# A change to a kernel

A Trainium2 kernel in Tile. Each change is traced through the code before it is run; then its result is given, and at the end why.

## The kernel

This version passes the check below. Parts that the changes do not touch are left out, as marked.

~~~python
from contextlib import ExitStack
import numpy as np
import concourse.bass as bass
import concourse.tile as tile
from concourse import mybir
from concourse._compat import with_exitstack
from concourse.masks import make_causal_mask, make_identity, make_lower_triangular
F32 = mybir.dt.float32
I32 = mybir.dt.int32
AF = mybir.ActivationFunctionType
ALU = mybir.AluOpType
AX = mybir.AxisListType
PSUM = bass.MemoryType.PSUM
P = 128
B = 8
C = 256
KC = C // P
N = 1024
HF = 512
IMG = 32
# ... lines 21 to 29 stand in the diff
        self.psC = ctx.enter_context(tc.tile_pool(name="psC", bufs=1, space=PSUM))
# ... lines 31 to 39 stand in the diff
        nc.gpsimd.memset(self.ones, 1.0 / C)
        self.eps5 = self.constant(1e-5, "eps5")
        self.eps6 = self.constant(1e-6, "eps6")
    def constant(self, value, name):
        t = self.const.tile([P, 1], F32, name=name)
        self.nc.gpsimd.memset(t, value)
        return t
    def bankA(self, name="pa"):
        return self.psA.tile([P, N], F32, tag="A", name=name)
    def bankB(self, name="pb"):
        return self.psB.tile([P, HF], F32, tag="B", name=name)
    def bankC(self, name="pc"):
        return self.psC.tile([P, N], F32, tag="C", name=name)
    def load(self, pool, name, rearr=None, eng=None, **kw):
        src = self.dram[name]
        if rearr:
            src = src.rearrange(rearr, **kw)
        t = pool.tile(list(src.shape), F32, tag=f"w_{name}", name=f"w_{name}")
        (eng or self.nc.sync).dma_start(out=t, in_=src)
        return t
    def linear(self, ps, w, src, m, cols, k=KC):
        for i in range(k):
            self.nc.tensor.matmul(
                ps, lhsT=w[:, i, m], rhs=src[:, i, cols], start=(i == 0), stop=(i == k - 1)
            )
    def channel_mean(self, src):
        ps = self.bankB("stat")
        for k in range(KC):
            self.nc.tensor.matmul(
                ps, lhsT=self.ones, rhs=src[:, k, :], start=(k == 0), stop=(k == KC - 1)
            )
        return ps
    def rsqrt(self, out, in_, eps):
        self.nc.scalar.activation(out, in_, AF.Ln, bias=eps)
        self.nc.scalar.activation(out, out, AF.Exp, scale=-0.5)
    def layer_norm(self, dst, src, tmp, eps, affine=None):
        nc = self.nc
        for h in range(N // HF):
            cols = bass.ts(h, HF)
            mean = self.channel_mean(src[:, :, cols])
            xc = tmp.tile([P, KC, HF], F32, tag="ln_xc", name="ln_xc")
            for k in range(KC):
                nc.vector.tensor_tensor(xc[:, k, :], src[:, k, cols], mean, ALU.subtract)
            nc.scalar.activation(dst[:, :, cols], xc, AF.Square)
            var = self.channel_mean(dst[:, :, cols])
            r = tmp.tile([P, HF], F32, tag="ln_r", name="ln_r")
            self.rsqrt(r, var, eps)
            for k in range(KC):
                if affine is None:
                    nc.gpsimd.tensor_tensor(dst[:, k, cols], xc[:, k, :], r, ALU.mult)
                else:
                    g, b = affine
                    nc.vector.scalar_tensor_tensor(
                        dst[:, k, cols], xc[:, k, :], g(k), r, ALU.mult, ALU.mult
                    )
                    nc.gpsimd.tensor_scalar(
                        dst[:, k, cols], dst[:, k, cols], b(k), None, ALU.add
                    )
    def rms_norm(self, dst, src, tmp, w, b, eps):
        nc = self.nc
        for h in range(N // HF):
            cols = bass.ts(h, HF)
            nc.scalar.activation(dst[:, :, cols], src[:, :, cols], AF.Square)
            ms = self.channel_mean(dst[:, :, cols])
            r = tmp.tile([P, HF], F32, tag="ln_r", name="ln_r")
            self.rsqrt(r, ms, eps)
            for k in range(KC):
                nc.vector.scalar_tensor_tensor(
                    dst[:, k, cols], src[:, k, cols], w(k), r, ALU.mult, ALU.mult
                )
                nc.gpsimd.tensor_scalar(dst[:, k, cols], dst[:, k, cols], b(k), None, ALU.add)
def img(ap):
    return ap.rearrange("p (h w) -> p h w", w=IMG)
def depthwise(nc, out, src, taps, bias=None):
    for t in range(9):
        win = src[:, t // 3 : t // 3 + IMG, t % 3 : t % 3 + IMG]
        if t == 0:
            nc.scalar.activation(
                out, win, AF.Identity, scale=taps(t), bias=0.0 if bias is None else bias
            )
        else:
            nc.vector.scalar_tensor_tensor(out, win, taps(t), out, ALU.mult, ALU.add)
def layer0(net):
    tc, nc = net.tc, net.nc
    NH = 4
    SCALE = 32 ** (-0.5)
    with ExitStack() as ctx:
        wp = ctx.enter_context(tc.tile_pool(name="l0w", bufs=1))
        vec = net.load(wp, "l0_vec")
        nb = 10
        g, bb, m, v = (vec[:, i * nb : (i + 1) * nb] for i in range(4))
        o0 = 4 * nb
        n1w, n1b, n2w, n2b, gm1, gm2 = (
            (lambda k, i=i: vec[:, o0 + 2 * i + k : o0 + 2 * i + k + 1]) for i in range(6)
        )
        pe_taps = vec[:, o0 + 12 : o0 + 30].rearrange("p (k t) -> p k t", t=9)
        dw_taps = vec[:, o0 + 30 : o0 + 102].rearrange("p (k t) -> p k t", t=9)
        wq = net.load(wp, "l0_wq", "(k p) o -> p k o", p=P)
        wkk = net.load(wp, "l0_wk", "(k p) o -> p k o", p=P)
        wv = net.load(wp, "l0_wv", "(k p) o -> p k o", p=P)
        wproj = net.load(wp, "l0_wproj", "(k p) o -> p k o", p=P)
        wpi = net.load(wp, "l0_wpi", "(k p) o -> p k o", p=P, eng=nc.scalar)
        wpo = net.load(wp, "l0_wpo", "(k p) o -> p k o", p=P, eng=nc.scalar)
        fwd = net.load(wp, "l0_fwd", eng=nc.scalar)
        inv = net.load(wp, "l0_inv", eng=nc.scalar)
        with tc.tile_pool(name="l0i", bufs=1) as ini:
            fsel = net.load(ini, "l0_fsel")
            fftp = net.load(ini, "l0_fftp")
            gam2 = net.load(ini, "l0_gam2")
            st = wp.tile([P, 2 * nb], F32, name="bn_st")
            s, t = st[:, :nb], st[:, nb:]
            net.rsqrt(s, v, net.eps5)
            nc.vector.tensor_tensor(s, s, g, ALU.mult)
# ... lines 153 to 157 left out
            pw = wp.tile([P, KC, 9], F32, name="pe_w")
            for k in range(KC):
                nc.vector.tensor_scalar(pw[:, k, :], pe_taps[:, k, :], s[:, 6 + k : 7 + k], None, ALU.mult)
            gain = wp.tile([P, C], F32, name="gain")
# ... lines 162 to 164 left out
        wk = ctx.enter_context(tc.tile_pool(name="l0", bufs=1))
        dbl = ctx.enter_context(tc.tile_pool(name="l0d", bufs=2))
        def sc(i):
            return s[:, i : i + 1]
        def sh(i):
            return t[:, i : i + 1]
        vpad = wk.tile([P, KC, PAD, PAD], F32, name="vpad")
        nc.gpsimd.memset(vpad.rearrange("p k h w -> p (k h w)"), 0.0)
        va = wk.tile([P, N // P, 6, 64], F32, name="va")
        nc.gpsimd.memset(va.rearrange("p t h d -> p (t h d)"), 1.0)
        hpads = [wk.tile([P, PAD, PAD], F32, tag=f"hpad{i}", name=f"hpad{i}") for i in range(2)]
        for hp in hpads:
            nc.gpsimd.memset(hp.rearrange("p h w -> p (h w)"), 0.0)
        def attention(b):
            x = net.x[b]
            xn = wk.tile([P, KC, N], F32, tag="xn", name="xn")
# ... lines 181 to 184 left out
            for i, (w, dst) in enumerate(((wq, q), (wkk, k), (wv, None))):
                for c in range(KC):
# ... lines 187 to 190 left out
                    if dst is None:
                        nc.vector.tensor_scalar(o[:, c, :], ps, sc(j), sh(j), ALU.mult, ALU.add)
                        nc.scalar.activation(
                            vpad[:, c, 1 : 1 + IMG, 1 : 1 + IMG], img(ps), AF.Identity,
                            scale=sc(j), bias=sh(j),
# ... lines 196 to 235 left out
            for h in range(NH):
# ... lines 237 to 256 left out
                rr = wk.tile([P, N], F32, tag="rr", name="rr")
# ... lines 258 to 269 left out
        def ffn(b):
            x = net.x[b]
            xn = wk.tile([P, KC, N], F32, tag="xn2", name="xn2")
            net.rms_norm(xn, x, dbl, n2w, n2b, net.eps6)
            hg = wk.tile([P, 4, 4, 2, P], F32, tag="hg", name="hg")
            for i in range(4):
                accs = []
                for j, c in enumerate((i, 4 + i)):
                    hp = hpads[j]
# ... lines 279 to 286 left out
                for pc in range(2):
                    a0, a1 = (
# ... lines 289 to 294 left out
            for pr in range(4):
                for pc in range(2):
# ... lines 297 to 314 left out
                    for c in range(KC):
                        xt = img(x[:, c, :])[:, tok[0], tok[1]]
# ... lines 317 to 322 left out
def layer1(net):
    tc, nc = net.tc, net.nc
    D = 64
    nc.scalar.preload_act_table_set("natural_log_exp_and_others")
    with ExitStack() as ctx:
        wp = ctx.enter_context(tc.tile_pool(name="l1w", bufs=1))
        wk = ctx.enter_context(tc.tile_pool(name="l1", bufs=1))
        dbl = ctx.enter_context(tc.tile_pool(name="l1d", bufs=2))
        tri = ctx.enter_context(tc.tile_pool(name="l1t", bufs=3))
        vec = net.load(wp, "l1_vec")
# ... lines 333 to 346 left out
        def group_norm(ps, n, gsel, g, b):
            st = dbl.tile([P, 2, 6], F32, tag="gn_st", name="gn_st")
# ... lines 349 to 366 left out
        def sample(b):
# ... lines 368 to 371 left out
            scale, shift = group_norm(ps, D, gsel1, col(0, D), col(1, D))
# ... lines 373 to 377 left out
            for h in range(2):
                po = net.bankB("off")
                for t in range(9):
                    dy, dx = t // 3, t % 3
# ... lines 382 to 418 left out
            for h in range(2):
                cols = bass.ts(h, HF)
                nc.vector.tensor_tensor(s[:, cols], acc[h * D : (h + 1) * D, :HF], xd[:, cols], ALU.add)
            for k in range(KC):
# ... lines 423 to 428 left out
                scale, shift = group_norm(ps, P, gsel3, col(2 + k), col(4 + k))
# ... lines 430 to 434 left out
def layer2_attention(net):
    tc, nc = net.tc, net.nc
    NT = N // P
    nc.scalar.preload_act_table_set("natural_log_exp_and_others")
    with ExitStack() as ctx:
        wp = ctx.enter_context(tc.tile_pool(name="l2w", bufs=1))
        wk = ctx.enter_context(tc.tile_pool(name="l2", bufs=1))
        dbl = ctx.enter_context(tc.tile_pool(name="l2d", bufs=2))
        vec = net.load(wp, "l2_vec")
        wq, wkk, wv = (net.load(wp, f"l2_w{n}", "(k p) o -> p k o", p=P) for n in "qkv")
# ... lines 445 to 454 left out
        after = wp.tile([P, NT, NT], F32, name="after")
# ... lines 456 to 464 left out
        def sample(b):
            x = net.x[b]
            xn = wk.tile([P, KC, N], F32, tag="xn", name="xn")
# ... lines 468 to 486 left out
            pr = wk.tile([P, off[NT]], F32, tag="pr", name="pr")
            nm = dbl.tile([P, NT], F32, tag="nm", name="nm")
            sums = dbl.tile([P, NT], F32, tag="sums", name="sums")
            for i in range(NT):
# ... lines 491 to 502 left out
                nc.scalar.activation(
                    pr[:, off[i] : off[i + 1]], ps[:, :n], AF.Exp, scale=1.0 / 16, bias=m,
                    accum_out=sums[:, i : i + 1],
# ... lines 506 to 521 left out
            for g in range(2):
# ... lines 523 to 539 left out
                cols = bass.ts(g, HF)
# ... lines 541 to 564 left out
def layer2_ffn(net):
    tc, nc = net.tc, net.nc
    NT = N // P
    H = 1024
    PICKED = N // 2 - 1
    with ExitStack() as ctx:
        wp = ctx.enter_context(tc.tile_pool(name="l2fw", bufs=1))
        dbl = ctx.enter_context(tc.tile_pool(name="l2fd", bufs=2))
        vec = net.load(wp, "l2f_vec")
# ... lines 574 to 578 left out
        def sample(b):
            x = net.x[b]
            xn = dbl.tile([P, KC, N], F32, tag="xn", name="xn")
# ... lines 582 to 594 left out
            cnt = dbl.tile([P, 3, NT], F32, tag="cnt", name="cnt")
            nc.vector.memset(cnt[:, 1, 0:1], 0.0)
            junk = dbl.tile([P, N], F32, tag="junk", name="junk")
            for t in range(NT):
                w = wcol[:, t : t + 1]
                nc.vector.tensor_scalar(junk, wrow, w, None, ALU.is_gt, ALU.add, accum_out=cnt[:, 0, t : t + 1])
                if t:
                    nc.vector.tensor_scalar(
                        junk[:, : t * P], wrow[:, : t * P], w, None, ALU.is_equal, ALU.add,
                        accum_out=cnt[:, 1, t : t + 1],
                    )
                nc.vector.scalar_tensor_tensor(
                    junk[:, :P], wrow[:, bass.ts(t, P)], w, earlier, ALU.is_equal, ALU.mult,
                    accum_out=cnt[:, 2, t : t + 1],
# ... lines 609 to 621 left out
            for h in range(2):
                cols = bass.ts(h, HF)
# ... lines 624 to 636 left out
def layer3_attention(net):
    tc, nc = net.tc, net.nc
    NT = N // P
    SCALE = 32 ** (-0.5)
    nc.scalar.preload_act_table_set("natural_log_exp_and_others")
    with ExitStack() as ctx:
        wp = ctx.enter_context(tc.tile_pool(name="l3w", bufs=1))
        wk = ctx.enter_context(tc.tile_pool(name="l3", bufs=1))
        dbl = ctx.enter_context(tc.tile_pool(name="l3d", bufs=2))
        tri = ctx.enter_context(tc.tile_pool(name="l3t", bufs=4))
        vec = net.load(wp, "l3_vec")
        wq, wkk, wv = (net.load(wp, f"l3_w{n}", "(k p) o -> p k o", p=P) for n in "qkv")
# ... lines 649 to 653 left out
        vas = [wk.tile([P, NT, 4, 3, 32], F32, tag=f"va{i}", name=f"va{i}") for i in range(2)]
        for va in vas:
            nc.gpsimd.memset(va.rearrange("p t g j d -> p (t g j d)"), 1.0)
        def sample(b):
            x = net.x[b]
            xn = wk.tile([P, KC, N], F32, tag="xn", name="xn")
# ... lines 660 to 668 left out
            va = vas[b % 2]
# ... lines 670 to 676 left out
            for g in range(4):
                acc = net.bankC("av")
                for kt in range(NT):
                    for j in range(2):
# ... lines 681 to 683 left out
                        for hh in range(2):
                            nc.tensor.matmul(
                                ps[:, bass.ts(hh, HF)],
                                lhsT=k[r : r + 32, c, bass.ts(kt, P)],
# ... lines 688 to 691 left out
                        nc.scalar.activation(e, ps, AF.Square, scale=SCALE, bias=five)
                        lhsT = va[:, kt, g].rearrange("p j d -> p (j d)")[:, 32 * j : 32 * j + 64]
                        for hh in range(2):
                            nc.tensor.matmul(
                                acc[64 * j : 64 * j + 64, bass.ts(hh, HF)], lhsT=lhsT, rhs=e[:, bass.ts(hh, HF)],
                                start=(kt == 0), stop=(kt == NT - 1),
                            )
                for j in range(2):
                    h = 2 * g + j
                    c, r = h // 4, 32 * (h % 4)
                    me = slice(r, r + 32)
                    num = acc[96 * j : 96 * j + 32]
                    den = acc[32 + 32 * j : 64 + 32 * j]
                    rr = wk.tile([P, N], F32, tag="rr", name="rr")
                    nc.scalar.activation(rr[me], den, AF.Ln)
                    nc.scalar.activation(rr[me], rr[me], AF.Exp, scale=-1.0)
                    nc.vector.tensor_tensor(o[me, c, :], num, rr[me], ALU.mult)
            for c in range(KC):
                nc.gpsimd.tensor_scalar(o[:, c, :], o[:, c, :], bv(c), None, ALU.add)
            for c in range(KC):
                for h in range(2):
                    cols = bass.ts(h, HF)
                    ps = net.bankB("proj")
                    net.linear(ps, wo, o, bass.ts(c, P), cols)
                    nc.vector.scalar_tensor_tensor(x[:, c, cols], ps, bo(c), x[:, c, cols], ALU.add, ALU.add)
        for b in range(B):
            sample(b)
def layer3_experts(net):
    tc, nc = net.tc, net.nc
    NT = N // P
    E = 8
    with ExitStack() as ctx:
        wp = ctx.enter_context(tc.tile_pool(name="l3fw", bufs=1))
        dbl = ctx.enter_context(tc.tile_pool(name="l3fd", bufs=2))
        vec = net.load(wp, "l3f_vec")
        wr = net.load(wp, "l3f_wr", "(k p) o -> p k o", p=P)
        sel = net.load(wp, "l3f_sel")
        before = net.load(wp, "l3f_before")
        b2 = net.load(wp, "l3f_b2")
        w1 = net.load(wp, "l3f_w1", "e (k p) o -> p e k o", p=P)
        w2 = net.load(wp, "l3f_w2", "e (k p) o -> p e k o", p=P, eng=nc.scalar)
        before = before.rearrange("p (e f) -> p e f", f=E)
        def sample(b):
            x = net.x[b]
            xn = dbl.tile([P, KC, N], F32, tag="xn", name="xn")
            net.layer_norm(xn, x, dbl, net.eps5)
            for c in range(KC):
                nc.gpsimd.tensor_tensor(x[:, c, :], x[:, c, :], xn[:, c, :], ALU.add)
            ps = net.bankB("lg")
            for t in range(NT):
                net.linear(ps[:, bass.ts(t, E)], xn, wr, bass.ts(t, P), slice(0, E))
            pr = dbl.tile([P, NT, E], F32, tag="pr", name="pr")
            nc.vector.tensor_copy(pr, ps[:, : NT * E].rearrange("p (t e) -> p t e", e=E))
            red = dbl.tile([P, NT], F32, tag="red", name="red")
            def each(v):
                return v.unsqueeze(2).to_broadcast([P, NT, E])
            nc.vector.tensor_reduce(red, pr, AX.X, ALU.max)
            nc.vector.tensor_tensor(pr, pr, each(red), ALU.subtract)
            nc.scalar.activation(pr, pr, AF.Exp)
            nc.vector.tensor_reduce(red, pr, AX.X, ALU.add)
            nc.vector.reciprocal(red, red)
            nc.vector.tensor_tensor(pr, pr, each(red), ALU.mult)
            mine = pr.unsqueeze(3).to_broadcast([P, NT, E, E])
            other = pr.unsqueeze(2).to_broadcast([P, NT, E, E])
            gt = dbl.tile([P, NT, E, E], F32, tag="gt", name="gt")
            eq = dbl.tile([P, NT, E, E], F32, tag="eq", name="eq")
            nc.vector.tensor_tensor(gt, other, mine, ALU.is_gt)
            nc.vector.tensor_tensor(eq, other, mine, ALU.is_equal)
            nc.vector.tensor_tensor(eq, eq, before.unsqueeze(1).to_broadcast([P, NT, E, E]), ALU.mult)
            nc.vector.tensor_tensor(gt, gt, eq, ALU.add)
            rank = dbl.tile([P, NT, E], F32, tag="rank", name="rank")
            nc.vector.tensor_reduce(rank, gt, AX.X, ALU.add)
            nc.vector.scalar_tensor_tensor(rank, rank, 1.5, pr, ALU.is_lt, ALU.mult)
            nc.vector.tensor_reduce(red, rank, AX.X, ALU.add)
            nc.vector.tensor_scalar(red, red, 1e-12, None, ALU.max)
            nc.vector.reciprocal(red, red)
            nc.vector.tensor_tensor(rank, rank, each(red), ALU.mult)
            ps = net.bankA("cT")
            for t in range(NT):
                nc.tensor.transpose(ps[:E, bass.ts(t, P)], rank[:, t, :], net.ident)
            cT = dbl.tile([E, N], F32, tag="cT", name="cT")
            nc.vector.tensor_copy(cT, ps[:E])
            for h in range(2):
                cols = bass.ts(h, HF)
                acc = net.bankC("moe")
                for c in range(KC):
                    nc.tensor.matmul(
                        acc[:, bass.ts(c, HF)], lhsT=b2[:, bass.ts(c, P)], rhs=cT[:, cols], start=True, stop=False
                    )
                for e in range(E):
                    pc = net.bankB("ce")
                    nc.tensor.matmul(pc, lhsT=sel[:, e, :], rhs=cT[:, cols], start=True, stop=True)
                    ph = net.bankA("h")
                    hs = dbl.tile([P, KC, HF], F32, tag="hs", name="hs")
                    for m in range(KC):
                        pm = ph[:, bass.ts(m, HF)]
                        net.linear(pm, w1[:, e], xn, bass.ts(m, P), cols)
                        nc.scalar.activation(hs[:, m, :], pm, AF.Gelu, bias=vec[:, 2 * e + m : 2 * e + m + 1])
                        nc.vector.tensor_tensor(hs[:, m, :], hs[:, m, :], pc, ALU.mult)
                    for c in range(KC):
                        for m in range(KC):
                            nc.tensor.matmul(
                                acc[:, bass.ts(c, HF)], lhsT=w2[:, e, m, bass.ts(c, P)], rhs=hs[:, m, :],
                                start=False, stop=(e == E - 1 and m == KC - 1),
                            )
                for c in range(KC):
# ... lines 798 to 808 stand in the diff
def _cols(v):
    v = np.asarray(v).reshape(-1)
    return np.ascontiguousarray(v.reshape(-1, P).T)
def _fourier():
    a = np.arange(8)
    basis, sel = [], []
    for v in range(5):
        for u in range(8):
            if v in (0, 4) and u > 4:
                continue
            row = np.zeros(40)
            if v in (0, 4):
                row[u * 5 + v] += 0.5
                row[(-u) % 8 * 5 + v] += 0.5
            else:
                row[u * 5 + v] = 1.0
            ph = 2 * np.pi * (u * a[:, None] + v * a[None, :]) / 8
            if v in (0, 4) and u in (0, 4):
                basis.append(np.cos(ph) / 8)
                sel.append(row)
            else:
                basis += [np.cos(ph) * np.sqrt(2) / 8, np.sin(ph) * np.sqrt(2) / 8]
                sel += [row, row]
    basis, sel = np.array(basis), np.array(sel)
    f = np.zeros((8, 2, 8, 2, 64))
    for p in range(2):
        f[:, p, :, p, :] = basis.transpose(1, 2, 0)
    f = f.reshape(P, P)
    return f.astype(np.float32), f.T.copy().astype(np.float32), np.tile(sel, (2, 1)).T.copy().astype(np.float32)
def pack(i):
    d = {"x": i["x"].reshape(B, C, N)}
    z = {k[8:]: v for k, v in i.items() if k.startswith("L0_conv_")}
    heads = np.arange(512).reshape(4, 128)
    v_rows = heads[:, 64:].reshape(-1)
    def padded(a, lo, fill, at32=None):
        a = a[heads[:, lo : lo + 32]]
        o = np.full((4, 64) + a.shape[2:], fill, a.dtype)
        o[:, :32] = a
        if at32 is not None:
            o[:, 32] = at32
        return o.reshape((256,) + a.shape[2:])
    for n, lo in (("q", 0), ("k", 32)):
        d[f"l0_w{n}"] = np.ascontiguousarray(padded(z["qkv_w"], lo, 0).T)
    d["l0_wv"] = np.ascontiguousarray(z["qkv_w"][v_rows].T)
    d["l0_wproj"] = np.ascontiguousarray(z["proj_w"].T)
    d["l0_wpi"] = np.ascontiguousarray(z["pi_w"].T)
    d["l0_wpo"] = np.ascontiguousarray(z["po_w"].T)
    cols = []
    for n, fill in (("g", 0), ("b", 0), ("m", 0), ("v", 1)):
        a = z[f"qkv_{n}"]
        cols += [
            _cols(padded(a, 0, fill)),
            _cols(padded(a, 32, fill, 1 if n == "b" else None)),
            _cols(a[v_rows]), _cols(z[f"pe_{n}"]), _cols(z[f"proj_{n}"]),
        ]
    cols += [_cols(z[n]) for n in ("norm1_w", "norm1_b", "norm2_w", "norm2_b", "gamma1", "gamma2")]
    cols.append(z["pe_w"].reshape(KC, P, 9).transpose(1, 0, 2).reshape(P, -1))
    cols.append(z["dw_w"].reshape(8, P, 9).transpose(1, 0, 2).reshape(P, -1))
    d["l0_vec"] = np.concatenate(cols, 1)
    d["l0_fwd"], d["l0_inv"], d["l0_fsel"] = _fourier()
    d["l0_fftp"] = np.ascontiguousarray(z["fft_p"].reshape(C, 40).T)
    d["l0_gam2"] = np.tile(z["gamma2"].reshape(1, C), (P, 1))
    z = {k[8:]: v for k, v in i.items() if k.startswith("L1_conv_")}
    d["l1_w1"] = z["w1"].T
    d["l1_woff"] = z["w_off"].reshape(18, 64, 9).transpose(1, 2, 0)
    d["l1_wdef"] = z["w_def"].reshape(64, 64, 9).transpose(1, 2, 0)
    d["l1_w3"] = z["w3"].T
    p = np.arange(P)
    d["l1_vec"] = np.concatenate(
        [np.tile(z[n].reshape(64, 1), (2, 1)) for n in ("g1", "b1")]
        + [_cols(z[n]) for n in ("g3", "b3")]
        + [-(p % IMG).astype(np.float32)[:, None]]
        + [-(4 * c + p // IMG).astype(np.float32)[:, None] for c in range(8)], 1
    )
    d["l1_gsel1"] = np.kron(np.eye(32), np.full((2, 2), 0.5)).astype(np.float32)
    d["l1_gsel3"] = np.kron(np.eye(16), np.full((8, 8), 0.125)).astype(np.float32)
    tap, yy, xx = np.meshgrid(np.arange(9), np.arange(IMG), np.arange(IMG), indexing="ij")
    d["l1_base"] = np.stack([yy + tap // 3 - 1, xx + tap % 3 - 1], 1).reshape(18, N).astype(np.float32)
    d["l1_sel"] = np.repeat(np.eye(18, dtype=np.float32)[:, :, None], P, 2)
    z = {k[8:]: v for k, v in i.items() if k.startswith("L2_attn_")}
    for n, w in (("q", "Wq"), ("k", "Wk"), ("v", "Wv"), ("1", "W1"), ("2", "W2")):
        d[f"l2_w{n}"] = z[w].T
    d["l2_vec"] = np.concatenate(
        [_cols(z[n]) for n in ("bq", "bk", "bv", "b1", "b2", "g_ln", "beta_ln", "g_lnff", "beta_lnff")], 1
    )
    z = {k[7:]: v for k, v in i.items() if k.startswith("L2_ffn_")}
    d["l2f_wr"] = np.tile(z["wr"], (1, P))
    d["l2f_w1"], d["l2f_w2"] = z["w1"], z["w2"]
    d["l2f_vec"] = np.concatenate([_cols(z["b1"]), _cols(z["b2"]), np.tile(z["br"].reshape(1, 1), (P, 1))], 1)
    z = {k[8:]: v for k, v in i.items() if k.startswith("L3_attn_")}
    for j, n in enumerate("qkv"):
        d[f"l3_w{n}"] = z["qkv_w"][j * C : (j + 1) * C].T
    d["l3_wo"] = z["proj_w"].T
    d["l3_vec"] = np.concatenate([_cols(z["qkv_b"]), _cols(z["proj_b"])], 1)
    z = {k[7:]: v for k, v in i.items() if k.startswith("L3_ffn_")}
    d["l3f_wr"] = z["router_w"].T
    d["l3f_w1"], d["l3f_w2"], d["l3f_b2"] = z["w1"], z["w2"], z["b2"]
# ... lines 906 to 911 stand in the diff
    from concourse.bass_utils import run_bass_kernel_spmd as _run
    nc = _bacc.Bacc("TRN2", target_bir_lowering=False, num_devices=1)
    arrays = {f"in_{k}_dram": v for k, v in pack({k: np.asarray(v) for k, v in inputs.items()}).items()}
    dram = {
        k[3:-5]: nc.dram_tensor(k, v.shape, mybir.dt.from_np(v.dtype), kind="ExternalInput").ap()
        for k, v in arrays.items()
    }
    out = nc.dram_tensor("out_0_dram", (B, C, N), F32, kind="ExternalOutput").ap()
    with tile.TileContext(nc) as tc:
        network(tc, dram, out)
    r = _run(nc, [arrays], core_ids=[0])
    return r.results[0]["out_0_dram"].reshape(B, C, IMG, IMG)
~~~

## The check

Each version is built for the chip and then run in the instruction-level simulator with its race detector on. The run must end, and the outputs must be finite and agree with the reference within bounds. A version can fail by a data race, a semaphore race, a deadlock, NaN or inf, wrong values, a read of memory that it has not written, or a refusal by the build. The simulator fills memory that was never written with NaN and refuses most reads of bytes that still belong to an earlier tile. Tile gives a tile its slot at its first write; tiles of one tag take their slots in the order in which the code first writes them, while other ready work may be reordered; a deadlock over slots is found when the kernel is built.

## Change 1, to the kernel above

~~~diff
--- before.py
+++ after.py
@@ -21,9 +21,10 @@
 PAD = IMG + 2
 FILL = -2.0**15 + 1.0
 class Net:
-    def __init__(self, ctx, tc, dram, out):
+    def __init__(self, ctx, tc, dram, out, src=None):
         self.tc, self.nc, self.dram, self.out = tc, tc.nc, dram, out
         nc = self.nc
+        src = src or [dram["x"][b].rearrange("(k p) n -> p k n", p=P) for b in range(B)]
         self.const = ctx.enter_context(tc.tile_pool(name="const", bufs=1))
         xpool = ctx.enter_context(tc.tile_pool(name="x", bufs=1))
         self.psA = ctx.enter_context(tc.tile_pool(name="psA", bufs=2, space=PSUM))
@@ -31,9 +32,7 @@
         self.psB = ctx.enter_context(tc.tile_pool(name="psB", bufs=2, space=PSUM))
         self.x = [xpool.tile([P, KC, N], F32, tag=f"x{b}", name=f"x{b}") for b in range(B)]
         for b in range(B):
-            nc.sync.dma_start(
-                out=self.x[b], in_=dram["x"][b].rearrange("(k p) n -> p k n", p=P)
-            )
+            nc.sync.dma_start(out=self.x[b], in_=src[b])
         self.ident = self.const.tile([P, P], F32, name="ident")
         make_identity(nc, self.ident)
         self.ones = self.const.tile([P, P], F32, name="ones")
@@ -798,11 +797,367 @@
                     nc.vector.tensor_tensor(x[:, c, cols], acc[:, bass.ts(c, HF)], x[:, c, cols], ALU.add)
         for b in range(B):
             sample(b)
-LAYERS = [layer0, layer1, layer2_attention, layer2_ffn, layer3_attention, layer3_experts]
+class Fast:
+    def __init__(self, ctx, tc, dram, out):
+        self.tc, self.nc, self.dram, self.out = tc, tc.nc, dram, out
+        nc = self.nc
+        self.const = ctx.enter_context(tc.tile_pool(name="const", bufs=1))
+        self.dpool = ctx.enter_context(tc.tile_pool(name="acts", bufs=1, space=bass.MemoryType.DRAM))
+        self.ident = self.const.tile([P, P], F32, name="ident")
+        make_identity(nc, self.ident)
+        self.unit = self.const.tile([P, P], F32, name="unit")
+        nc.gpsimd.memset(self.unit, 1.0)
+        self.mean64 = self.const.tile([P, 64], F32, name="mean64")
+        nc.gpsimd.memset(self.mean64, 1.0 / C)
+        self.eps5 = self.constant(1e-5, "eps5")
+        self.eps6 = self.constant(1e-6, "eps6")
+        self.sums = self.dpool.tile([P, 256], F32, name="sums0")
+        self.src = [dram["x"][b].rearrange("(k p) n -> p k n", p=P) for b in range(B)]
+        self.stage = 0
+    def constant(self, value, name):
+        t = self.const.tile([P, 1], F32, name=name)
+        self.nc.gpsimd.memset(t, value)
+        return t
+    load = Net.load
+    linear = Net.linear
+    rsqrt = Net.rsqrt
+    def next_buffers(self, last):
+        self.stage += 1
+        if last:
+            return [self.out[b].rearrange("(k p) n -> p k n", p=P) for b in range(B)]
+        return [
+            self.dpool.tile([P, KC, N], F32, tag=f"d{self.stage}_{b}", name=f"d{self.stage}_{b}")
+            for b in range(B)
+        ]
+    def pinned(self, *ins):
+        for i in ins:
+            self.tc.keep_in_program_order(i)
+def spread(main, others):
+    (gen, n), rest = main, [[g, m, 0] for g, m in others]
+    for i in range(n):
+        for r in rest:
+            while r[2] < r[1] and r[2] * n <= i * r[1]:
+                next(r[0], None)
+                r[2] += 1
+        next(gen, None)
+    for g in [gen] + [r[0] for r in rest]:
+        for _ in g:
+            pass
+def fast0(net, dst):
+    tc, nc = net.tc, net.nc
+    NH, KD = 4, 32
+    SCALE = KD ** (-0.5)
+    QG = 256
+    NT = N // P
+    with ExitStack() as ctx:
+        wp = ctx.enter_context(tc.tile_pool(name="f0w", bufs=1))
+        one = ctx.enter_context(tc.tile_pool(name="f0a", bufs=1))
+        two = ctx.enter_context(tc.tile_pool(name="f0b", bufs=2))
+        three = ctx.enter_context(tc.tile_pool(name="f0c", bufs=3))
+        four = ctx.enter_context(tc.tile_pool(name="f0d", bufs=4))
+        psS = ctx.enter_context(tc.tile_pool(name="f0s", bufs=1, space=PSUM))
+        psM = ctx.enter_context(tc.tile_pool(name="f0m", bufs=2, space=PSUM))
+        nc.scalar.preload_act_table_set("natural_log_exp_and_others")
+        vec = net.load(wp, "f0_vec")
+        nb = 8
+        g, bb, m, v = (vec[:, i * nb : (i + 1) * nb] for i in range(4))
+        n1w, n1b, n2w, n2b, gm1 = (
+            (lambda k, i=i: vec[:, 4 * nb + 2 * i + k : 4 * nb + 2 * i + k + 1]) for i in range(5)
+        )
+        o0 = 4 * nb + 10
+        pe_taps = vec[:, o0 : o0 + 18].rearrange("p (k t) -> p k t", t=9)
+        dw_taps = vec[:, o0 + 18 : o0 + 90].rearrange("p (k t) -> p k t", t=9)
+        wqk = net.load(wp, "f0_wqk", "(k p) o -> p k o", p=P)
+        wv = net.load(wp, "f0_wv", "(k p) o -> p k o", p=P)
+        wproj = net.load(wp, "f0_wproj", "(k p) o -> p k o", p=P)
+        wpi = net.load(wp, "l0_wpi", "(k p) o -> p k o", p=P, eng=nc.scalar)
+        wpo = net.load(wp, "l0_wpo", "(k p) o -> p k o", p=P, eng=nc.scalar)
+        fwd = net.load(wp, "l0_fwd", eng=nc.scalar)
+        inv = net.load(wp, "l0_inv", eng=nc.scalar)
+        st = wp.tile([P, 2 * nb], F32, name="bn_st")
+        s, t = st[:, :nb], st[:, nb:]
+        pw = wp.tile([P, KC, 9], F32, name="pe_w")
+        pib = wp.tile([P, 8], F32, name="pib")
+        gain = wp.tile([P, C], F32, name="gain")
+        def bank(name):
+            return psM.tile([P, HF], F32, tag="m", name=name)
+        with tc.tile_pool(name="f0i", bufs=1) as ini:
+            fsel = net.load(ini, "l0_fsel")
+            fftp = net.load(ini, "l0_fftp")
+            gam2 = net.load(ini, "l0_gam2")
+            net.rsqrt(s, v, net.eps5)
+            nc.vector.tensor_tensor(s, s, g, ALU.mult)
+            nc.vector.tensor_tensor(t, m, s, ALU.mult)
+            nc.vector.tensor_tensor(t, bb, t, ALU.subtract)
+            ps = bank("nb")
+            for j in range(4):
+                w = wqk[:, :, bass.ts(j, P)] if j < 2 else wv[:, :, bass.ts(j - 2, P)]
+                for k in range(KC):
+                    nc.tensor.matmul(ps[:, j : j + 1], lhsT=w[:, k, :], rhs=n1b(k), start=(k == 0), stop=(k == KC - 1))
+            for j in range(8):
+                for k in range(KC):
+                    nc.tensor.matmul(
+                        ps[:, 4 + j : 5 + j], lhsT=wpi[:, k, bass.ts(j, P)], rhs=n2b(k),
+                        start=(k == 0), stop=(k == KC - 1),
+                    )
+            nbt = ini.tile([P, 4], F32, name="nbt")
+            nc.vector.tensor_tensor(nbt, ps[:, :4], s[:, :4], ALU.mult)
+            nc.vector.tensor_tensor(t[:, :4], t[:, :4], nbt, ALU.add)
+            nc.vector.tensor_copy(pib, ps[:, 4:12])
+            for w, n in ((wqk, n1w), (wv, n1w), (wpi, n2w)):
+                for k in range(KC):
+                    nc.vector.tensor_scalar(w[:, k, :], w[:, k, :], n(k), None, ALU.mult)
+            for k in range(KC):
+                nc.vector.tensor_tensor(s[:, 6 + k : 7 + k], s[:, 6 + k : 7 + k], gm1(k), ALU.mult)
+                nc.vector.tensor_tensor(t[:, 6 + k : 7 + k], t[:, 6 + k : 7 + k], gm1(k), ALU.mult)
+                dg = ini.tile([P, P], F32, tag=f"dg{k}", name=f"dg{k}")
+                nc.vector.tensor_scalar(dg, net.ident, s[:, 6 + k : 7 + k], None, ALU.mult)
+                ps = bank("row")
+                nc.tensor.matmul(ps[:, :P], lhsT=net.unit, rhs=dg, start=True, stop=True)
+                for i in range(KC):
+                    nc.vector.tensor_tensor(
+                        wproj[:, i, bass.ts(k, P)], wproj[:, i, bass.ts(k, P)], ps[:, :P], ALU.mult
+                    )
+            for k in range(KC):
+                nc.vector.tensor_scalar(pw[:, k, :], pe_taps[:, k, :], s[:, 4 + k : 5 + k], None, ALU.mult)
+            ps = bank("gain")
+            nc.tensor.matmul(ps[:, :C], lhsT=fsel, rhs=fftp, start=True, stop=True)
+            nc.vector.tensor_tensor(gain, ps[:, :C], gam2, ALU.mult)
+        S = psS.tile([P, NH, 2, QG], F32, tag="S", name="S")
+        A = psS.tile([P, KC, QG], F32, tag="A", name="A")
+        D = psS.tile([P, 2, QG], F32, tag="D", name="D")
+        xs, qs, ks, vas, os = ({} for _ in range(5))
+        def sc(i):
+            return s[:, i : i + 1]
+        def sh(i):
+            return t[:, i : i + 1]
+        def normed(b, tag):
+            x = xs[b]
+            xn = one.tile([P, KC, N], F32, tag=tag, name="xn")
+            nc.scalar.activation(xn, x, AF.Square)
+            ps = bank("ms")
+            for k in range(KC):
+                for h in range(2):
+                    nc.tensor.matmul(
+                        ps[64 * h : 64 * h + 64], lhsT=net.mean64, rhs=xn[:, k, bass.ts(h, HF)],
+                        start=(k == 0), stop=(k == KC - 1),
+                    )
+            r = two.tile([P, HF], F32, tag="r", name="r")
+            net.rsqrt(r, ps, net.eps6)
+            for h in range(2):
+                pr = bank("rb")
+                nc.tensor.matmul(
+                    pr, lhsT=net.unit[64 * h : 64 * h + 1, :], rhs=r[64 * h : 64 * h + 1, :], start=True, stop=True
+                )
+                cols = bass.ts(h, HF)
+                nc.vector.tensor_tensor(
+                    xn[:, :, cols], x[:, :, cols], pr.unsqueeze(1).to_broadcast([P, KC, HF]), ALU.mult
+                )
+            return xn
+        def depthwise(out, src, taps, bias=None):
+            nc.scalar.activation(out, src, AF.Identity, scale=taps(4), bias=0.0 if bias is None else bias)
+            for t_ in (0, 1, 2, 3, 5, 6, 7, 8):
+                dy, dx = t_ // 3 - 1, t_ % 3 - 1
+                to, fr = (
+                    v_[:, max(0, -s_ * dy) : IMG - max(0, s_ * dy), max(0, -s_ * dx) : IMG - max(0, s_ * dx)]
+                    for v_, s_ in ((out, 1), (src, -1))
+                )
+                nc.vector.scalar_tensor_tensor(to, fr, taps(t_), to, ALU.mult, ALU.add)
+        def before_attention(b):
+            x = xs[b] = three.tile([P, KC, N], F32, tag="x", name="x")
+            nc.sync.dma_start(out=x, in_=net.src[b])
+            yield
+            xn = normed(b, "xn")
+            yield
+            v = one.tile([P, KC, N], F32, tag="v", name="v")
+            for c in range(KC):
+                for h in range(2):
+                    ps = bank("v")
+                    net.linear(ps, wv, xn, bass.ts(c, P), bass.ts(h, HF))
+                    nc.scalar.activation(
+                        v[:, c, bass.ts(h, HF)], ps, AF.Identity, scale=sc(2 + c), bias=sh(2 + c)
+                    )
+                    yield
+            for d, (j, name) in ((qs, (0, "q")), (ks, (1, "k"))):
+                d[b] = two.tile([P, N], F32, tag=name, name=name)
+                for h in range(2):
+                    ps = bank("qk")
+                    net.linear(ps, wqk, xn, bass.ts(j, P), bass.ts(h, HF))
+                    nc.scalar.activation(d[b][:, bass.ts(h, HF)], ps, AF.Identity, scale=sc(j), bias=sh(j))
+                    yield
+            va = vas[b] = two.tile([P, NT, KC, P], F32, tag="va", name="va")
+            for t2 in range(0, NT, 2):
+                ps = bank("vT")
+                for i in range(2):
+                    for c in range(KC):
+                        nc.tensor.transpose(ps[:, bass.ts(2 * i + c, P)], v[:, c, bass.ts(t2 + i, P)], net.ident)
+                nc.scalar.copy(va[:, t2 : t2 + 2].rearrange("p t c d -> p (t c d)"), ps)
+                yield
+            o = os[b] = two.tile([P, KC, N], F32, tag="o", name="o")
+            for c in range(KC):
+                depthwise(img(o[:, c, :]), img(v[:, c, :]), lambda t_, c=c: pw[:, c, t_ : t_ + 1], sh(4 + c))
+                yield
+        def attention(b):
+            q, k, va = qs[b], ks[b], vas[b]
+            o = os[b]
+            steps = [(gq, kt) for gq in range(N // QG) for kt in range(NT)]
+            es = {}
+            def values(i):
+                gq, kt = steps[i]
+                e = es.pop(i)
+                first, last = kt == 0, kt == NT - 1
+                for fresh, lhs, out in (
+                    (True, lambda h: net.unit[:, 0:32], lambda h: D[32 * h : 32 * h + 32, gq % 2, :]),
+                    (True, lambda h: va[:, kt, 0, 32 * h : 32 * h + 32], lambda h: A[32 * h : 32 * h + 32, 0, :]),
+                    (False, lambda h: va[:, kt, 1, 32 * h : 32 * h + 32], lambda h: A[32 * h : 32 * h + 32, 1, :]),
+                ):
+                    for h in range(NH):
+                        nc.tensor.matmul(
+                            out(h), lhsT=lhs(h), rhs=e[:, h, :], start=first and fresh, stop=last,
+                            skip_group_check=True,
+                        )
+                if last:
+                    finish(gq)
+            def finish(gq):
+                cols = bass.ts(gq, QG)
+                d = two.tile([P, QG], F32, tag="d", name="d")
+                nc.scalar.copy(d, D[:, gq % 2, :])
+                nc.sync.dma_start(
+                    out=net.sums[16 * b + 4 * gq : 16 * b + 4 * gq + 4, :], in_=d[0:P:32, :]
+                )
+                rr = two.tile([P, QG], F32, tag="rr", name="rr")
+                nc.scalar.activation(rr, d, AF.Ln)
+                nc.scalar.activation(rr, rr, AF.Exp, scale=-1.0)
+                av = two.tile([P, KC, QG], F32, tag="av", name="av")
+                nc.vector.tensor_tensor(av, A, rr.unsqueeze(1).to_broadcast([P, KC, QG]), ALU.mult)
+                nc.gpsimd.tensor_tensor(o[:, :, cols], o[:, :, cols], av, ALU.add)
+                if gq % 2:
+                    h = gq // 2
+                    x = xs[b]
+                    for c in range(KC):
+                        ps = bank("proj")
+                        net.linear(ps, wproj, o, bass.ts(c, P), bass.ts(h, HF))
+                        xc = x[:, c, bass.ts(h, HF)]
+                        nc.vector.scalar_tensor_tensor(xc, ps, sh(6 + c), xc, ALU.add, ALU.add)
+            for i, (gq, kt) in enumerate(steps):
+                for h in range(NH):
+                    nc.tensor.matmul(
+                        S[:, h, i % 2, :], lhsT=k[32 * h : 32 * h + 32, bass.ts(kt, P)],
+                        rhs=q[32 * h : 32 * h + 32, bass.ts(gq, QG)], start=True, stop=True,
+                    )
+                e = es[i] = three.tile([P, NH, QG], F32, tag="e", name="e")
+                nc.scalar.activation(e, S[:, :, i % 2, :], AF.Exp, scale=SCALE)
+                if i:
+                    values(i - 1)
+                yield
+            values(len(steps) - 1)
+            yield
+        def ffn(b):
+            x = xs[b]
+            xn = normed(b, "xn2")
+            yield
+            hg = one.tile([P, 4, 4, 2, P], F32, tag="hg", name="hg")
+            def patches(a, pc):
+                return a.rearrange("p (pr r w) -> p pr r w", r=8, w=IMG)[:, :, :, 16 * pc : 16 * pc + 16]
+            def paired(i, pc):
+                return hg[:, i, :, pc, :].rearrange("p pr (r w) -> p pr r w", w=16)
+            a1 = {}
+            for i in range(8):
+                hp = three.tile([P, N], F32, tag="hp", name="hp")
+                for h in range(2):
+                    ps = bank("pi")
+                    net.linear(ps, wpi, xn, bass.ts(i, P), bass.ts(h, HF))
+                    nc.scalar.activation(hp[:, bass.ts(h, HF)], ps, AF.Identity, bias=pib[:, i : i + 1])
+                a = a1[i] = (four if i < 4 else two).tile([P, N], F32, tag="a1" if i < 4 else "a2", name="a")
+                depthwise(img(a), img(hp), lambda t_, i=i: dw_taps[:, i, t_ : t_ + 1])
+                if i == 3:
+                    for j in range(4):
+                        for pc in range(2):
+                            net.pinned(nc.scalar.activation(paired(j, pc), patches(a1[j], pc), AF.Gelu))
+                    net.pinned(nc.scalar.preload_act_table_set("natural_log_exp_and_others"))
+                if i >= 4:
+                    for pc in range(2):
+                        w = paired(i - 4, pc)
+                        nc.gpsimd.tensor_tensor(w, w, patches(a, pc), ALU.mult)
+                yield
+            for pr in range(4):
+                for pc in range(2):
+                    rows, wide = slice(8 * pr, 8 * pr + 8), slice(16 * pc, 16 * pc + 16)
+                    ps = bank("po")
+                    for k in range(4):
+                        nc.tensor.matmul(
+                            ps[:, :C], lhsT=hg[:, k, pr, pc, :], rhs=wpo[:, k, :],
+                            start=(k == 0), stop=(k == 3),
+                        )
+                    u = two.tile([P, C], F32, tag="u", name="u")
+                    nc.scalar.copy(u, ps[:, :C])
+                    ps = bank("fft")
+                    nc.tensor.matmul(ps[:, :C], lhsT=fwd, rhs=u, start=True, stop=True)
+                    f = two.tile([P, C], F32, tag="f", name="f")
+                    nc.vector.tensor_tensor(f, ps[:, :C], gain, ALU.mult)
+                    for c in range(KC):
+                        nc.tensor.matmul(
+                            ps[:, C + c * P : C + (c + 1) * P], lhsT=f[:, bass.ts(c, P)], rhs=inv, start=True, stop=True
+                        )
+                    xt = x.rearrange("p k (h w) -> p k h w", w=IMG)[:, :, rows, wide]
+                    nc.vector.tensor_tensor(
+                        xt, ps[:, C:].rearrange("p (k h w) -> p k h w", k=KC, w=16), xt, ALU.add
+                    )
+                    yield
+            nc.sync.dma_start(out=dst[b], in_=x)
+            yield
+        NB, NA, NF = 16, 33, 18
+        for _ in before_attention(0):
+            pass
+        for b in range(B):
+            others = []
+            if b:
+                others.append((ffn(b - 1), NF))
+            if b + 1 < B:
+                others.append((before_attention(b + 1), NB))
+            spread((attention(b), NA), others)
+        for _ in ffn(B - 1):
+            pass
+GENERAL = [layer0, layer1, layer2_attention, layer2_ffn, layer3_attention, layer3_experts]
+LAYERS = [fast0, layer1, layer2_attention, layer2_ffn, layer3_attention, layer3_experts]
+LEAST, MOST = 1e-25, 1e30
+def beyond(fast, flag):
+    nc, tc = fast.nc, fast.tc
+    with tc.tile_pool(name="bey", bufs=1) as pool, tc.tile_pool(name="beyp", bufs=1, space=PSUM) as pp:
+        t = pool.tile([P, 256], F32, name="bey_t")
+        nc.sync.dma_start(out=t, in_=fast.sums)
+        junk = pool.tile([P, 256], F32, name="bey_j")
+        cnt = pool.tile([P, 2], F32, name="bey_c")
+        nc.vector.tensor_scalar(junk, t, LEAST, None, ALU.is_ge, ALU.add, accum_out=cnt[:, 0:1])
+        nc.vector.tensor_scalar(junk, t, MOST, None, ALU.is_le, ALU.add, accum_out=cnt[:, 1:2])
+        nc.vector.tensor_tensor(cnt[:, 0:1], cnt[:, 0:1], cnt[:, 1:2], ALU.add)
+        nc.vector.tensor_scalar(cnt[:, 0:1], cnt[:, 0:1], 511.5, None, ALU.is_lt)
+        ps = pp.tile([P, 1], F32, name="bey_p")
+        nc.tensor.matmul(ps, lhsT=fast.unit, rhs=cnt[:, 0:1], start=True, stop=True)
+        nc.vector.tensor_scalar(flag, ps, 0.5, None, ALU.is_gt)
 @with_exitstack
-def network(ctx: ExitStack, tc: tile.TileContext, dram, out, layers=None):
-    net = Net(ctx, tc, dram, out)
-    for layer in layers or LAYERS:
+def network(ctx: ExitStack, tc: tile.TileContext, dram, out, layers=None, whole=True):
+    flag = ctx.enter_context(tc.tile_pool(name="flag", bufs=1)).tile([P, 1], I32, name="flag")
+    layers = layers or LAYERS
+    quick = [f for f in layers if f.__name__.startswith("fast")]
+    with ExitStack() as inner:
+        fast = Fast(inner, tc, dram, out)
+        for f in quick:
+            dst = fast.next_buffers(f is layers[-1])
+            f(fast, dst)
+            fast.src = dst
+        if whole:
+            beyond(fast, flag)
+        if len(quick) < len(layers):
+            with ExitStack() as rest:
+                general(rest, tc, dram, out, layers[len(quick):], fast.src)
+    if whole:
+        again = tc.nc.values_load(flag[0:1, 0:1])
+        with tc.If(again > 0), ExitStack() as inner:
+            general(inner, tc, dram, out, GENERAL)
+def general(ctx, tc, dram, out, layers, src=None):
+    net = Net(ctx, tc, dram, out, src)
+    for layer in layers:
         layer(net)
     for b in range(B):
         net.nc.sync.dma_start(out=out[b].rearrange("(k p) n -> p k n", p=P), in_=net.x[b])
@@ -906,6 +1261,22 @@
     d["l3f_vec"] = _cols(z["b1"])
     d["l3f_sel"] = np.repeat(np.eye(8, dtype=np.float32)[:, :, None], P, 2)
     d["l3f_before"] = np.tile(np.tril(np.ones((8, 8), np.float32), -1).reshape(1, 64), (P, 1))
+    z = {k[8:]: v for k, v in i.items() if k.startswith("L0_conv_")}
+    heads = np.arange(512).reshape(4, 128)
+    q_rows, k_rows = heads[:, :32].reshape(-1), heads[:, 32:64].reshape(-1)
+    v_of = (64 * np.arange(4)[None, :, None] + 32 * np.arange(2)[:, None, None] + np.arange(32)).reshape(-1)
+    v_rows = heads[:, 64:].reshape(-1)[v_of]
+    d["f0_wqk"] = z["qkv_w"][np.concatenate([q_rows, k_rows])].T
+    d["f0_wv"] = z["qkv_w"][v_rows].T
+    d["f0_wproj"] = z["proj_w"].T[v_of]
+    cols = []
+    for n in "gbmv":
+        a = z[f"qkv_{n}"]
+        cols += [_cols(a[q_rows]), _cols(a[k_rows]), _cols(a[v_rows]), _cols(z[f"pe_{n}"][v_of]), _cols(z[f"proj_{n}"])]
+    cols += [_cols(z[n]) for n in ("norm1_w", "norm1_b", "norm2_w", "norm2_b", "gamma1")]
+    cols.append(z["pe_w"][v_of].reshape(KC, P, 9).transpose(1, 0, 2).reshape(P, -1))
+    cols.append(z["dw_w"].reshape(8, P, 9).transpose(1, 0, 2).reshape(P, -1))
+    d["f0_vec"] = np.concatenate(cols, 1)
     return {k: np.ascontiguousarray(v) for k, v in d.items()}
 def kernel(**inputs):
     import concourse.bacc as _bacc
~~~

### Trace

1. Hunks in order.
   - `Net.__init__` gains `src`, and the x load reads `src[b]`.
   - `Fast` adds constants, the DRAM tiles `sums0` and `d1_b`, and aliases of `Net` methods.
   - `spread` interleaves generators.
   - `fast0` replaces `layer0`. Its PSUM tiles are `S`, `A`, `D` and tag `m`. Its SBUF pools have 1, 2, 3 and 4 buffers.
   - `beyond` turns the sums into `flag`.
   - `network` runs the fast part, then the rest, then a conditional `general` over `GENERAL`.
   - `pack` adds `f0_wqk`, `f0_wv`, `f0_wproj` and `f0_vec`.

2. PSUM space. `S` is 4·2·256·4 = 8192 B, 4 banks. `A` and `D` are 2048 B each, 1 bank each. Tag `m` has 2 slots of 2048 B. The total is 8 banks, exactly full. `beyond` opens its pool after `fast0` has closed, and `Net` needs 4+2+2 = 8 banks only after `beyond` has closed. It fits.

3. SBUF space in `fast0`, bytes per partition.
   - Weights: vec 544, wqk, wv and wproj 6144, wpi 8192, wpo 4096, fwd and inv 1024, st, pw and pib 192, gain 1024; 21216 in all.
   - One buffer: 8192·3 + 16384 = 40960.
   - Two buffers: r 2048, q and k 8192, va 8192, o 8192, d and rr 2048, av 2048, a2 4096, u and f 2048; 36864·2 = 73728.
   - Three: (8192+4096+4096)·3 = 49152. Four: 16384.
   - Constants and flag: about 1376. `f0i`: about 3616.
   - The sum is 206432 against about 208 KiB. The later layers gain about 1.4 KB beside `Net`; their totals rest partly on left-out lines.

4. Do the score matmuls collide? `S[:, h]` starts at byte 2048h, so head h, row tile 32h, always owns bank h. The Trainium skill's PSUM page forbids two row tiles in one bank at once, and here they hit four banks. ScalarE reads one half while the next matmul wants the other half of the same bank. Tile orders two engines in one bank, so that pair costs time only.

5. Accumulation in `A`. At kt=0 the component-0 matmul in quadrant h has `start=True` and clears the bank's bits for that quadrant. Component 1 follows with `start=False`, finds clear bits in columns 256..511 and overwrites. From kt=1 to 7 both add. The Trainium skill's PSUM page gives this as a working idiom: `first_mm` only on the first, disjoint columns. In `D`, gq=1 clears bits while half 0 is already complete, and its data stays. At gq=2 half 0 is rewritten after `nc.scalar.copy(d, D[:, gq % 2, :])` of gq=0, a tracked access.

6. `normed`. The mean matmuls go to partitions 0..63 and 64..127, and their quadrants are disjoint, so k=0/h=1 does not clear h=0. All 128 rows of `ps` are written before `rsqrt`. The broadcast takes `unit[64:65]` and `r[64:65]`, with equal start partitions and an allowed row start. The two `rb` results use different slots, and a reused slot waits for its reader. The VectorE product has one PSUM input.

7. Folding. `nb` columns 0..3 are W·n1b from weights not yet scaled, written before the in-place scaling and tracked as WAR. t += s·W·n1b, which is right. `dg` holds s·gm1 on the diagonal, and unitᵀ·dg puts it as a row in every partition, matching output columns of `wproj`. `xc = ps + sh(6+c) + xc`, where the shift also holds gm1. The order v_of = 64h+32c+d matches `A[32h.., c]`, `va[:, kt, c, 32h..]`, the `wproj` rows and the pe taps.

8. Depthwise borders. For dy=-1, out rows are 1..31 and source rows 0..30. For dy=+1, out is 0..30 and source 1..31. The centre tap first writes the whole image, so every accumulated element exists. Zero padding is reproduced, and the pi bias is added before the taps and not outside the image.

9. Generator counts. `before_attention`: 1+1+4+4+4+2 = 16. `attention`: 32+1 = 33. `ffn`: 1+8+8+1 = 18. All match, and the drains finish any remainder. First trip: `before_attention(0)` is complete before `attention(0)`. Middle trip b=3: `ffn(2)`, `attention(3)` and `before_attention(4)` hold x2, x3 and x4 in three slots; x4 takes x1's slot, whose last reader is the store in `ffn(1)` one round earlier. Last: b=7 has no successor, then `ffn(7)`.

10. Can slots deadlock? No `m` tile is held across a `yield`. Within a chunk, `ms` is read by `rsqrt` before the second `rb` needs its slot. `a1` has four slots for i=0..3, freed by the Gelus at i=3. `e` has three and at most two are live. `hg` of the next sample is first written after the previous `po` matmuls in code order. Pinning Gelus to program order adds no backward edge.

11. FFT block. `ps[:, :C]` is complete and multiplied into `f` before the second matmuls start in columns 256..511 of the same bank. They depend on `f`, so the bit clear harms nothing. Pixel index r·16+p·8+b of `_fourier` matches `paired` and `patches`.

12. Are all `sums` rows written? Rows 16b+4gq..+3, b=7, gq=3 end at 127, and 8·4·4 = 128 rows are written. `d[0:P:32, :]` is a DMA source stepping partitions in dim 0 only. In `beyond` each row counts 256+256 = 512 when in range, 512 < 511.5 is false, and flag is 0.

13. The exponent without maximum subtraction: the sums must lie between 1e-25 and 1e30. Normalised activations make that plausible, but input values are not printed. Out of range, the conditional `general` rewrites `out` from the original x.

14. The build side. `keep_in_program_order` and `values_load` have no other use in the printed lines, and `tc.If(again > 0)` holds a whole network with fresh pools. `flag` is written by VectorE before the load, and its pool outlives both. `DRAM` tiles `d1_b` are written by `dst[b]` stores before `Net` reads them under `src[b]`, and `inner` keeps them open. No printed line shows a refusal.

15. Weighing. No certain fault was found. The riskiest access is the shared bank `A` with `start=first and fresh`, closed by component 0 coming first in each quadrant. What remains is the conditional's build, space in partly hidden layers, and sensitivity of later selections to changed rounding. The forecast is that the version passes.

Verdict before the run: it passes the check (chance of passing: 73 in 100).

### Result

The version passed the check. It also gave the right result on a Trainium2 chip.

## Why change 1 passed

A near version deadlocked:

~~~text
DeadlockException: Deadlock detected!
Tile x_2058 (needed by I-2059, InstDMACopy from kernel.py::968) is waiting for a slot of tag 'x' (without tag= or offset=, a tile's tag is its name) of pool 'f0c' (bufs=3); all of that tag's slots are held by x_1037, x_202, x_299.
Tile xn_1102 (needed by I-1103, InstActivation from kernel.py::937) is waiting for a slot of tag 'xn' (without tag= or offset=, a tile's tag is its name) of pool 'f0a' (bufs=1); all of that tag's slots are held by xn_1021.
If the tiles on a line above must be live at the same time, raise bufs= for their tag or give some of them another tag.
  line 1292, in kernel: with tile.TileContext(nc) as tc:
~~~

From that version to this one:

~~~diff
--- before.py
+++ after.py
@@ -927,12 +927,12 @@
         A = psS.tile([P, KC, QG], F32, tag="A", name="A")
         D = psS.tile([P, 2, QG], F32, tag="D", name="D")
-        xs, qs, ks, vas, os, pes = ({} for _ in range(6))
+        xs, qs, ks, vas, os = ({} for _ in range(5))
         def sc(i):
             return s[:, i : i + 1]
         def sh(i):
             return t[:, i : i + 1]
-        def normed(b):
+        def normed(b, tag):
             x = xs[b]
-            xn = one.tile([P, KC, N], F32, tag="xn", name="xn")
+            xn = one.tile([P, KC, N], F32, tag=tag, name="xn")
             nc.scalar.activation(xn, x, AF.Square)
             ps = bank("ms")
@@ -968,5 +968,5 @@
             nc.sync.dma_start(out=x, in_=net.src[b])
             yield
-            xn = normed(b)
+            xn = normed(b, "xn")
             yield
             v = one.tile([P, KC, N], F32, tag="v", name="v")
@@ -994,11 +994,11 @@
                 nc.scalar.copy(va[:, t2 : t2 + 2].rearrange("p t c d -> p (t c d)"), ps)
                 yield
-            pe = pes[b] = one.tile([P, KC, N], F32, tag="pe", name="pe")
+            o = os[b] = two.tile([P, KC, N], F32, tag="o", name="o")
             for c in range(KC):
-                depthwise(img(pe[:, c, :]), img(v[:, c, :]), lambda t_, c=c: pw[:, c, t_ : t_ + 1], sh(4 + c))
+                depthwise(img(o[:, c, :]), img(v[:, c, :]), lambda t_, c=c: pw[:, c, t_ : t_ + 1], sh(4 + c))
                 yield
         def attention(b):
             q, k, va = qs[b], ks[b], vas[b]
-            o = os[b] = one.tile([P, KC, N], F32, tag="o", name="o")
+            o = os[b]
             steps = [(gq, kt) for gq in range(N // QG) for kt in range(NT)]
             es = {}
@@ -1029,8 +1029,7 @@
                 nc.scalar.activation(rr, d, AF.Ln)
                 nc.scalar.activation(rr, rr, AF.Exp, scale=-1.0)
-                nc.vector.tensor_tensor(
-                    o[:, :, cols], A, rr.unsqueeze(1).to_broadcast([P, KC, QG]), ALU.mult
-                )
-                nc.gpsimd.tensor_tensor(o[:, :, cols], o[:, :, cols], pes[b][:, :, cols], ALU.add)
+                av = two.tile([P, KC, QG], F32, tag="av", name="av")
+                nc.vector.tensor_tensor(av, A, rr.unsqueeze(1).to_broadcast([P, KC, QG]), ALU.mult)
+                nc.gpsimd.tensor_tensor(o[:, :, cols], o[:, :, cols], av, ALU.add)
                 if gq % 2:
                     h = gq // 2
@@ -1056,5 +1055,5 @@
         def ffn(b):
             x = xs[b]
-            xn = normed(b)
+            xn = normed(b, "xn2")
             yield
             hg = one.tile([P, 4, 4, 2, P], F32, tag="hg", name="hg")
~~~

The easiest place to break was the life of the single `xn` slot across interleaved generators. In round b=1, `spread` starts `ffn(0)` first. Its `normed` tile is read by every `net.linear(ps, wpi, xn, ...)` up to i=7. `before_attention(2)` calls `normed` at main step 3, after only the i=0 chunk of `ffn(0)`.

In the near version both used tag `xn` of `f0a` (bufs=1). The message fits: xn_1102, first written by an InstActivation (`AF.Square`), waits for xn_1021. Likely the cycle closes through tag `m`: the blocked `ms` bank must be first written before the later `pi` banks, whose matmuls alone release xn_1021. The waiting x_2058 is then a consequence, since x_202 is freed only when `ffn(0)` ends.

Here `normed(b, "xn2")` gives the ffn its own slot, so each tag's users follow one another. The rule, from the code and the message: a one-slot tag cannot serve two generators whose tiles overlap when the older tile's release needs something that is ordered behind the newer tile's blocked work, here the banks of tag `m`.

`pe` (one slot) had a similar overlap: `before_attention(b + 1)` reaches it at main step 29, before the last `finish` reads `pes[b]`. The overlap alone closes no cycle in the printed code: the `pe` writes take no bank of tag `m`, and the last `finish` does not need the newer `pe`. It occurs already in round b=0, and the message lists no tile waiting for `pe`. `o` in `two`, filled by `depthwise`, with `av` separate, removes this wait; it was not run alone.

The trace in hindsight. The forecast was right. Steps 9 and 10 carried it: the chunk counts 16, 33 and 18 and the slot review. Step 9 correctly frees x1's slot one round earlier. Step 10, though, covered `m`, `a1`, `e` and `hg` and never examined `xn` against `xn2`, where the near version failed, or the two slots of `o`. The result settles the builder doubts of step 14 (`keep_in_program_order`, `values_load`, the conditional), the space in partly hidden layers and the rounding concern of step 15; the chip result agrees. Steps 3, 13 and 14 rested partly on left-out lines or unprinted inputs.

To carry over. When generators are interleaved over shared pools, list for each one-slot tag every generator that uses it, and check at the real interleaving steps that the older tile's last read comes before the newer tile's first write.
